# A change to a kernel

A Trainium2 kernel in raw Bass. Each change is traced through the code before it is run; then its result is given, and at the end why.

## The inputs

From the reference program:

~~~python
kernel_name = 'mk_prb_d4_jaxref_r8_68fd24'
~~~

The reference program's inputs, by name, type and shape:

~~~text
L0_attn_x: float32 [1, 1024, 256]
L0_attn_wq: float32 [256, 256]
L0_attn_wk: float32 [256, 256]
L0_attn_wv: float32 [256, 256]
L0_attn_wo: float32 [256, 256]
L0_attn_fq1_w: float32 [16, 16]
L0_attn_fq1_b: float32 [16]
L0_attn_fq2_w: float32 [16, 16]
L0_attn_fq2_b: float32 [16]
L0_attn_fk1_w: float32 [16, 16]
L0_attn_fk1_b: float32 [16]
L0_attn_fk2_w: float32 [16, 16]
L0_attn_fk2_b: float32 [16]
L0_attn_norm_w: float32 [16]
L0_ffn_gate_cp: float32 [2033]
L0_ffn_up_cp: float32 [2033]
L0_ffn_down_cp: float32 [2033]
L1_attn_wq: float32 [256, 2048]
L1_attn_wk: float32 [256, 2048]
L1_attn_wv: float32 [256, 2048]
L1_attn_wo: float32 [2048, 256]
L1_ffn_gate_w: float32 [256, 7]
L1_ffn_expert_bias: float32 [7]
L1_ffn_shared_w1: float32 [1, 256, 256]
L1_ffn_shared_w2: float32 [1, 128, 256]
L1_ffn_routed_w1: float32 [7, 256, 256]
L1_ffn_routed_w2: float32 [7, 128, 256]
L2_attn_Wi: float32 [256, 256]
L2_attn_Wf: float32 [256, 256]
L2_attn_Wg: float32 [256, 256]
L2_attn_Wo: float32 [256, 256]
L2_attn_g_norm_weight: float32 [256]
L2_ffn_weight: float32 [256, 256]
L2_ffn_bias: float32 [256]
L3_attn_W_in: float32 [256, 256]
L3_attn_b_in: float32 [256]
L3_attn_W_gx: float32 [8, 32, 16]
L3_attn_b_gx: float32 [8, 16]
L3_attn_W_ga: float32 [8, 32, 16]
L3_attn_b_ga: float32 [8, 16]
L3_attn_a_real: float32 [128]
L3_attn_a_imag: float32 [128]
L3_attn_W_out: float32 [256, 256]
L3_attn_b_out: float32 [256]
L3_ffn_w_gate_up: float32 [2048, 256]
L3_ffn_w_proj: float32 [256, 1024]
~~~

## The kernel

This version passes the check below. Parts that the changes do not touch are left out, as marked.

~~~python
import numpy as np
from contextlib import ExitStack
import concourse.bass as bass
from concourse import mybir
F32 = mybir.dt.float32
F32R = mybir.dt.float32r
BF16 = mybir.dt.bfloat16
U8 = mybir.dt.uint8
I32 = mybir.dt.int32
ALU = mybir.AluOpType
ACT = mybir.ActivationFunctionType
AX = mybir.AxisListType
P = 128
T, D = 1024, 256
NT = T // P
KD = D // P
BW = 512
NB = T // BW
TPB = BW // P
# ... lines 20 to 23 left out
NI = I0 // P
N_CTRL = int(I0 * D / 128.9)
SPB = I0 * D // P
WIN = 5
POW = 4
SPR = WIN * POW
SPG = 32
SPH = 3 * SPG
# ... lines 32 to 43 left out
SPLIT = H1 - 2
assert LEAD < CAP <= 2 * LEAD and SLOTS < T and 2 * CAP <= BW and ROUNDS // 2 + 1 < SPLIT - 2
# ... lines 46 to 52 left out
TWO_PI = float(np.float32(6.2831845))
TINY = 2.0 ** -100
RING3 = 6
AHEAD = 9
TERN = (2 * I0 * D + D * I0) // P
TG = TERN // GRP
BF16_1E8 = (1 + 44 / 128) * 2.0 ** -27
EPS3 = 2.0 ** -23
# ... lines 61 to 66 stand in the diff
C_PAR = 768
C_OFF = 770
C_32ND = 771
C_COS = 772
A_Q, A_K, A_V, A_O = 0, 512, 1024, 1536
A_BD = 2048
A_COL = A_BD + 4 * P
# ... lines 74 to 80 left out
def build(nc, dram, out):
    ctx = ExitStack()
    with ctx:
        def sb(name, cols, dt=F32, parts=P):
            return ctx.enter_context(nc.sbuf_tensor(name, [parts, cols], dt))
        def sem(name):
            return ctx.enter_context(nc.semaphore(name))
        x = sb("x", NT * D)[:, :].rearrange("p (t d) -> p t d", t=NT)
        xT = sb("xT", KD * T)[:, :].rearrange("p (k t) -> p k t", k=KD)
# ... lines 90 to 97 left out
        minus_half = sb("minus_half", TPB)[:, :]
        small = sb("small", 64)[:, :]
# ... lines 100 to 103 left out
        with nc.sbuf_tensor("arena0", [P, ARENA0], F32) as arena0:
# ... lines 105 to 109 left out
        arena = sb("arena", ARENA)
# ... lines 111 to 113 left out
        ps = [ctx.enter_context(nc.psum_tensor(f"bank{b}", [P, BW], F32))[:, :] for b in range(8)]
# ... lines 115 to 130 left out
        bank_full = [sem(f"bank{b}_full") for b in range(8)]
# ... lines 132 to 143 left out
        def groups(ready, *shape):
            if not shape:
                return group(ready)
            return [groups(ready, *shape[1:]) for _ in range(shape[0])]
        def first(n):
            return isinstance(n, int) and n == 0
        def step(ins, done):
            ins.then_inc(done, 1)
            counts[done] = counts.get(done, 0) + 1
            return counts[done]
        x_loaded, const_loaded, spline_loaded, mask_loaded = (
            sem("x_loaded"), sem("const_loaded"), sem("spline_loaded"), sem("mask_loaded"))
        lA_loaded, lB_loaded, lD_loaded, bias2_loaded, raw_loaded = (
            sem("lA_loaded"), sem("lB_loaded"), sem("lD_loaded"), sem("bias2_loaded"), sem("raw_loaded"))
        dve_done, act_done, pool_done = sem("dve_done"), sem("act_done"), sem("pool_done")
        ln_var, ln_inv, xn_ready, xT_ready, x_added = (
            sem("ln_var"), sem("ln_inv"), sem("xn_ready"), sem("xT_ready"), sem("x_added"))
        spl_x, spl_first, spl_done = sem("spl_x"), sem("spl_first"), sem("spl_done")
        raw0_ready, v0_ready, f2_ready, f1_ready = (
            sem("raw0_ready"), sem("v0_ready"), sem("f2_ready"), sem("f1_ready"))
        kpar_ready, ktok_ready, st_ready, kv_read, kvbd_ready = (
            sem("kpar_ready"), sem("ktok_ready"), sem("st_ready"), sem("kv_read"), sem("kvbd_ready"))
        silu_ready, hid_ready, osq_ready, ostd_ready, on_ready, vpar_clear, vpar_ready, eps_ready = (
            sem("silu_ready"), sem("hid_ready"), sem("osq_ready"), sem("ostd_ready"), sem("on_ready"),
            sem("vpar_clear"), sem("vpar_ready"), sem("eps_ready"))
        w16_cast, tern_sum, tern_signs, tern_ready, wT3_ready = (
            sem("w16_cast"), sem("tern_sum"), sem("tern_signs"), sem("tern_ready"), sem("wT3_ready"))
        cs_loaded, wqk_loaded, wv_loaded, wo_loaded = (
            sem("cs_loaded"), sem("wqk_loaded"), sem("wv_loaded"), sem("wo_loaded"))
        aff_ready, score_ready, wsel_ready, wcol_ready, topk = (
            sem("aff_ready"), sem("score_ready"), sem("wsel_ready"), sem("wcol_ready"), sem("topk"))
        rope_half, qk_ready, v1_ready, smax_ready, exp_done, rinv_ready, prob_ready, pT_ready, oT1_ready = (
            sem("rope_half"), sem("qk_ready"), sem("v1_ready"), sem("smax_ready"), sem("exp_done"),
            sem("rinv_ready"), sem("prob_ready"), sem("pT_ready"), sem("oT1_ready"))
        esilu_ready, ehid_ready = sem("esilu_ready"), sem("ehid_ready")
        id16_ready, ln3_ready, b2q_ready, beats_clear = (
            sem("id16_ready"), sem("ln3_ready"), sem("b2q_ready"), sem("beats_clear"))
        bw_ready, bwT_ready, gate2_ready, scan_in, scan_sq, ms2_ready, std2_ready, z2_ready = (
            sem("bw_ready"), sem("bwT_ready"), sem("gate2_ready"), sem("scan_in"), sem("scan_sq"),
            sem("ms2_ready"), sem("std2_ready"), sem("z2_ready"))
        xh_ready, gate3_ready, cplx, cplx_act, col3, h3_ready, hsq_ready, hsq_used, ms3_ready, std3_ready, rst_loaded = (
# ... lines 185 to 190 stand in the diff
        win3_hi, win3_split, hid3_hi, hid3_split, hid3_used = (
            sem("win3_hi"), sem("win3_split"), sem("hid3_hi"), sem("hid3_split"), sem("hid3_used"))
        hre3_ready = sem("hre3_ready")
        bias2_added, hsq_kept = sem("bias2_added"), sem("hsq_kept")
        bias3_loaded, bias3_added = sem("bias3_loaded"), sem("bias3_added")
        affT_ready = sem("affT_ready")
        xT1_kept, cos_done = sem("xT1_kept"), sem("cos_done")
        xT_hi, wqk_hi, wqk_split, wo_hi, wo_split, raw_kept, oT1_hi = (
            sem("xT_hi"), sem("wqk_hi"), sem("wqk_split"), sem("wo_hi"), sem("wo_split"), sem("raw_kept"), sem("oT1_hi"))
        eprod_ready, ehid_hi = sem("eprod_ready"), sem("ehid_hi")
        idx_ready, rows_cleared, scattered, xg_loaded, combined = (
            sem("idx_ready"), sem("rows_cleared"), sem("scattered"), sem("xg_loaded"), sem("combined"))
        gathered = [sem(f"gathered{q}") for q in range(2 * NB)]
        xg_act, xg_dve, y_act, y_dve, y_stored = sem("xg_act"), sem("xg_dve"), sem("y_act"), sem("y_dve"), sem("y_stored")
        wr_loaded, rsilu_ready, rhid_ready = sem("wr_loaded"), sem("rsilu_ready"), sem("rhid_ready")
        w1s_loaded, w1s_hi, w1s_split, w2s_loaded, w2s_hi, w2s_split = (
            sem("w1s_loaded"), sem("w1s_hi"), sem("w1s_split"), sem("w2s_loaded"), sem("w2s_hi"), sem("w2s_split"))
        out_done = sem("out_done")
# ... lines 209 to 220 left out
        V = [m.cols(SPB) for _ in range(3)]
# ... lines 222 to 229 left out
        win, phase = [Carve(arena0, m.at + n * SPB).cols(SPB) for n in range(2)]
# ... lines 231 to 236 left out
        kpar = [m.grid(KD, T) for _ in range(2)]
# ... lines 238 to 240 left out
        hid0 = m.grid(NI, T)
# ... lines 242 to 244 left out
        vflat = [m.cols(2 * VP) for _ in range(2)]
# ... lines 246 to 248 left out
        def by_chunk(at):
            return zone[:, at:at + NI * T].rearrange("p (c w) -> p c w", c=NI)[:, :, 0:BW]
# ... lines 251 to 267 left out
        wqk = m.cols(2 * KD * DH)
        wqk2 = [z.cols(2 * KD * DH) for _ in range(2)]
# ... lines 270 to 320 left out
        c3 = [m.cols(T) for _ in range(15)]
# ... lines 322 to 347 left out
        for _ in range(NB):
# ... lines 349 to 374 left out
        for b in range(8):
            uses[b] += PER_HEAD[b] * SPLIT
        counts[x_added] += 4 * SPLIT
# ... lines 378 to 381 left out
        before = list(uses)
        left_by = [(v1_ready, 2 * SPLIT + 3), (v1_ready, 2 * SPLIT + 4), (smax_ready, 4 * SPLIT + 1), (smax_ready, 4 * SPLIT + 2)]
# ... lines 384 to 390 left out
        for b in range(8):
            uses[b] += PER_HEAD[b] * (H1 - SPLIT) - (b in (2, 3))
        counts[x_added] += 4 * (H1 - SPLIT)
# ... lines 394 to 398 left out
        g_xT[2], g_gate2 = [None] * NB, [[[None] * NB for _ in range(KD)] for _ in range(3)]
# ... lines 400 to 414 left out
        UNITS = NB * NI
# ... lines 416 to 427 left out
        g_out3[1], g_out3[2] = group(x_added, FIRST[0]), group(x_added, FIRST[1])
        g_down3[1] = [group(x_added, SUMS[3]), group(x_added, SUMS[0])]
        g_out3[3] = group(x_added, FIRST[2])
        def given_back(sem_of, n, last_of_block):
            b, q = divmod(n, NI)
            return last_of_block[b].full if q == NI - 1 else (sem_of, n + 1 - b)
# ... lines 434 to 442 stand in the diff
            sp.dma_start(lA[:, A_V:A_END], dram["lA"][:, A_V:A_END]).then_inc(lA_rest, 16)
            sp.dma_start(raw3, dram["tern"]).then_inc(raw_loaded, 16)
            sp.dma_start(lB, dram["lB"]).then_inc(lB_loaded, 16)
            sp.dma_start(lD, dram["lD"]).then_inc(lD_loaded, 16)
            sp.dma_start(bias2, dram["bias2"]).then_inc(bias2_loaded, 16)
# ... lines 448 to 451 left out
            sp.dma_start(wqk, dram["qk"][0]).then_inc(wqk_loaded, 16)
            sp.dma_start(cosT, dram["cossin"][:, 0:T]).then_inc(cs_loaded, 16)
            sp.dma_start(sinT, dram["cossin"][:, T:2 * T]).then_inc(cs_loaded, 16)
            sp.dma_start(wv1, dram["wv"][0]).then_inc(wv_loaded, 16)
            sp.dma_start(wo1, dram["wo"][0]).then_inc(wo_loaded, 16)
            sp.dma_start(wr[0], dram["wr"][:, 0:EXP_A]).then_inc(wr_loaded, 16)
            def next_wqk(h):
                sp.wait_ge(wqk_split, h + 1)
                sp.dma_start(wqk, dram["qk"][h + 1]).then_inc(wqk_loaded, 16)
            def next_wo(h):
                sp.wait_ge(wo_split, h + 1)
                sp.dma_start(wo1, dram["wo"][h + 1]).then_inc(wo_loaded, 16)
            def next_wv(pair):
                sp.wait_ge(wv_split, pair + 1)
                sp.dma_start(wv1, dram["wv"][pair + 1]).then_inc(wv_loaded, 16)
# ... lines 467 to 469 left out
            with sp.Fori(0, SPLIT // 2 - 1) as i:
# ... lines 471 to 475 left out
            next_wo(SPLIT - 2)
            next_wqk(SPLIT)
            next_wo(SPLIT - 1)
            sp.wait_ge(scattered, 2 * NT * 16)
            sp.dma_start(xg, xg_rows.rearrange("(t p) d -> p t d", p=P)).then_inc(xg_loaded, 16)
            sp.dma_start(wr[1], dram["wr"][:, EXP_A:]).then_inc(wr_loaded, 16)
            sp.wait_ge(wv_split, H1 // 2)
            sp.dma_start(w1s, dram["w1s"]).then_inc(w1s_loaded, 16)
            sp.wait_ge(wqk_split, H1)
            sp.dma_start(w2s, dram["w2s"]).then_inc(w2s_loaded, 16)
# ... lines 486 to 489 left out
            next_wo(SPLIT)
            sp.wait_ge(*g_wo2[1].ready)
            sp.dma_start(bias3, dram["bias3"]).then_inc(bias3_loaded, 16)
            sp.dma_start(rst3, dram["rst"]).then_inc(rst_loaded, 16)
# ... lines 494 to 498 left out
        def _(pe):
# ... lines 500 to 502 left out
            def stay_busy(g, cols, times):
                reuse(g)
                for _ in range(times):
                    pe.matmul(g.ps[:, 0:cols], ident, const[:, 0:cols], start=True, stop=True)
            def turn_xn(layer, xn, b):
                for k in range(KD):
                    g = g_xT[layer][b][k]
                    reuse(g)
                    for tt in range(TPB):
                        t = b * TPB + tt
# ... lines 513 to 537 left out
            def spline(c):
                pe.wait_ge(spl_x, c + 1)
                for s in range(2):
                    for w in range(3):
                        reuse(g_spl[c][w][s])
                    for w in range(3):
# ... lines 544 to 549 stand in the diff
                if b == 0:
                    pe.wait_ge(lA_loaded, 16)
                pe.wait_ge(xT_ready, KD * (b + 1))
                for mm in range(4):
                    base = (A_Q, A_K)[mm // KD] + (mm % KD) * P
                    wide(g_raw0[mm][b], lambda k: lA[:, base + k * D:base + k * D + P], xT, b)
                spline(b)
            pe.wait_ge(lA_rest, 16)
            for p in range(NT // 2):
                tall(g_v0[p], p, lambda t: [(xT[:, k, tok(t)], lA[:, A_V + k * D:A_V + (k + 1) * D]) for k in range(KD)])
# ... lines 560 to 574 left out
            for mm in range(4):
                for b in range(NB):
                    pe.wait_ge(*g_raw0[mm][b].ready)
# ... lines 578 to 619 left out
            for c in range(NT):
# ... lines 621 to 625 left out
                if c % TPB == 0:
                    pe.wait_ge(gu0_split, 6 + c // TPB * 2)
# ... lines 628 to 666 left out
            def project_qk(h, j, pair=None):
                mm, b = 1 - j % 2, j // 2
                if j == 0:
                    pe.wait_ge(wqk_split, h + 1)
# ... lines 671 to 740 left out
            def head(pair, c, more=True, more_v=True, base=HEAD0, beside=lambda: None):
                h, next_pair = pair * 2 + c, None if c else pair
                if more:
                    project_qk(h + 1, 0, next_pair)
                scores(h, [2])
                if more:
                    project_qk(h + 1, 1, next_pair)
                beside()
                turn_probs(h, 0, base)
                turn_probs(h, 1, base)
                scores(h, [3])
                if more:
                    project_qk(h + 1, 2)
                else:
                    stay_busy(g_wT3[0], BW, 1)
                weigh_values(h, pair, c, 0, base)
                turn_probs(h, 2, base)
                if more:
                    project_qk(h + 1, 3)
                weigh_values(h, pair, c, 1, base)
                turn_probs(h, 3, base)
                weigh_values(h, pair, c, 2, base)
                weigh_values(h, pair, c, 3, base)
                if c and more_v:
                    project_v(pair + 1, 0)
                if more:
                    scores(h + 1, [0, 1])
                for p in range(NT // 2):
                    project_out(h, p)
                    if c and more_v and p < NT // 2 - 1:
                        project_v(pair + 1, p + 1)
# ... lines 772 to 965 left out
            def collect(n):
                b, q = divmod(n, NI)
                if b == 0:
                    pe.wait_ge(*g_gu3[n][1].ready)
                else:
                    pe.wait_ge(hid3_split, n - NI + 1)
                for p, g in enumerate(g_down3[b]):
                    if q == 0:
                        reuse(g)
                    for tt in range(2):
                        if b == 0:
                            last = pe.matmul(g.ps[:, tt * D:(tt + 1) * D], whole3[:, n % RING3, tok(2 * p + tt)], pr_T[:, q, :],
                                             start=(q == 0 and tt == 0), stop=(q == NI - 1 and tt == 1), skip_group_check=True)
                            continue
                        for m, part in enumerate(parts(hid3p)):
                            last = pe.matmul(g.ps[:, tt * D:(tt + 1) * D], part[:, n % RING3, tok(2 * p + tt)], pr_T[:, q, :].bitcast(F32R),
                                             start=(q == 0 and tt == 0 and m == 0), stop=(q == NI - 1 and tt == 1 and m == 1), skip_group_check=True)
                    if q == NI - 1:
                        last.then_inc(g.full_sem, 1)
                if q < NI - 1:
                    last.then_inc(hid3_used, 1)
            def sum_features(b, late):
                g, first_unit = g_sq3[b], b * NI + 4 * late
# ... lines 989 to 996 left out
            def sum_squares(b):
                n, g = (b + 1) * NI - 1, g_ms3[b]
# ... lines 999 to 1001 left out
                for m, (part, weight) in enumerate(((sum3, const[:, C_32ND:C_32ND + 1]), (hsq3[n % RING3], ones[:, 0:1]))):
                    for tt in range(TPB):
                        last = pe.matmul(g.ps[:, tt:tt + 1], part[:, tok(tt)], weight, start=(m == 0 and tt == 0),
                                         stop=(m == 1 and tt == TPB - 1), skip_group_check=True)
# ... lines 1006 to 1010 left out
                for tt in range(2):
                    for k, part in enumerate((hre, him)):
                        last = pe.matmul(g.ps[:, tt * D:(tt + 1) * D], part[:, tok(2 * p + tt)], lD[:, D_OUT + k * D:D_OUT + (k + 1) * D],
                                         start=(k == 0), stop=(k == 1))
                last.then_inc(g.full_sem, 1)
# ... lines 1016 to 1028 stand in the diff
                    if n == NI + 5:
                        sum_features(1, False)
                    collect(n - 3)
            collect(UNITS - 3)
            pe.wait_ge(hre3_ready, 1)
            pe.wait_ge(h3_ready, 1)
            project_h(0)
            collect(UNITS - 2)
            sum_features(1, True)
            project_h(1)
            project_h(2)
            sum_squares(1)
            collect(UNITS - 1)
            project_h(3)
# ... lines 1043 to 1049 stand in the diff
                        g = g_xT[layer][b][k]
                        act.wait_ge(*g.full)
                        act.activation(xT[:, k, b * BW:(b + 1) * BW], g.ps, ACT.Copy).then_inc(g.ready_sem, 1)
            def first_cubics(c, after=lambda w: None):
                for w in range(3):
                    g = g_spl[c][w][0]
# ... lines 1056 to 1062 left out
            def round_x0(b):
                act.wait_ge(xT_ready, KD * (b + 1))
                for k in range(KD):
                    act.activation(x0p[0][:, k, b * BW:(b + 1) * BW].bitcast(F32R), xT[:, k, b * BW:(b + 1) * BW], ACT.Copy).then_inc(x0_hi, 1)
# ... lines 1067 to 1074 left out
            for b in range(NB):
                keep_xT(0, [b])
                for mm in range(4):
                    g = g_raw0[mm][b]
# ... lines 1079 to 1095 left out
            for n, (kind, b, half) in enumerate(g_f):
# ... lines 1097 to 1100 left out
                if kind == 0:
                    act.activation(f2s[:, n % 2, :], g.ps, ACT.Identity, scale=DK0 ** -0.5, bias=small[:, 8:9]).then_inc(g.ready_sem, 1)
                else:
                    act.activation(f2s[:, n % 2, :], g.ps, ACT.Identity, bias=lA[:, A_COL + 3:A_COL + 4]).then_inc(g.ready_sem, 1)
# ... lines 1105 to 1116 left out
            act.wait_ge(act_done, k)
            act.activation(small[:, 2:3], small[:, 1:2], ACT.Ln, bias=ones[:, 0:1]).then_inc(ln3_ready, 1)
# ... lines 1119 to 1135 left out
            for p, g in enumerate(g_sum0):
                act.wait_ge(*g.full)
                act.activation(kvbd[:, 2 * p:2 * p + 2, :], g.ps.rearrange("p (t d) -> p t d", t=2), ACT.Sqrt,
                               scale=1.0 / DK0, bias=small[:, 10:11]).then_inc(g.ready_sem, 1)
            for b in range(NB):
                for k in range(KD):
# ... lines 1142 to 1144 left out
                    act.activation(xT[:, k, at], g.ps, ACT.Copy).then_inc(xT1_kept, 1)
# ... lines 1146 to 1169 left out
            def round_wqk(h):
# ... lines 1171 to 1173 left out
                act.activation(wqk2[0].bitcast(F32R), wqk, ACT.Copy).then_inc(wqk_hi, 1)
# ... lines 1175 to 1178 left out
            def head(pair, c, more=True, more_v=True, base=HEAD0):
                h = pair * 2 + c
                for g in range(4):
                    act.wait_ge(smax_ready, h * 4 + (g + 1))
                    for t in (2 * g, 2 * g + 1):
                        lo = P if t == 0 else 0
                        last = act.activation(S1[:, t, lo:], S1[:, t, lo:], ACT.Exp, scale=-1.0, bias=nmax[:, t:t + 1], accum_out=rsum[:, t:t + 1])
                    last.then_inc(exp_done, 1)
                    if more and g == 1:
                        keep_raw(h + 1, 0)
                    if g == 2:
                        if more:
                            keep_raw(h + 1, 1)
                        keep_pT(h, 0, base)
                        keep_pT(h, 1, base)
                round_wo(h, base)
                if more_v and not c:
                    round_wv(pair + 1)
                if more:
                    keep_raw(h + 1, 2)
                keep_pT(h, 2, base)
                if more:
                    keep_raw(h + 1, 3)
                keep_oT(h, 0, base)
                keep_pT(h, 3, base)
                keep_oT(h, 1, base)
                if more_v:
                    round_wqk(h + 2)
                    if c:
                        keep_v(pair + 1)
            round_wqk(0)
            round_wv(0)
            for b in range(NB):
                act.wait_ge(*g_affT[b].full)
                act.activation(affT[:, b * BW:(b + 1) * BW], g_affT[b].ps[0:ER, :], ACT.Sigmoid, bias=lB[0:ER, B_BIAS:B_BIAS + 1]).then_inc(g_affT[b].ready_sem, 1)
# ... lines 1214 to 1256 left out
            def keep_ternary(ns):
                for n in ns:
# ... lines 1259 to 1263 left out
                    else:
                        act.activation(pr_T[:, :, (n - 4) * P:(n - 3) * P].bitcast(F32R), ps16.rearrange("p (q d) -> p q d", q=NI), ACT.Copy).then_inc(g.ready_sem, 1)
# ... lines 1266 to 1270 left out
            for b in range(NB):
                at = slice(b * BW, (b + 1) * BW)
                for half in range(KD):
# ... lines 1274 to 1276 left out
                    act.activation(fneg[:, half, at], g.ps, ACT.Sigmoid, scale=-1.0).then_inc(g.ready_sem, 1)
# ... lines 1278 to 1288 left out
            def silu_of(n):
                g = g_gu3[n][0]
                act.wait_ge(*g.full)
                if n >= 2:
                    act.wait_ge(hid_ready, NI * NB + n - 1)
                act.activation(silu3[:, n % 2, :], g.ps, ACT.Silu).then_inc(g.ready_sem, 1)
            def gates3(b):
                for n in (1, 0):
                    g = g_gate3[b][n]
                    act.wait_ge(*g.full)
                    act.activation(c3[2 + n][:, b * BW:(b + 1) * BW], g.ps, ACT.Tanh, scale=0.5, bias=small[:, 11 + n:12 + n]).then_inc(g.ready_sem, 1)
            for b in range(NB):
# ... lines 1301 to 1304 left out
                if b:
                    silu_of(1)
                for half in range(KD):
                    g = g_xh3[b][half]
                    act.wait_ge(*g.full)
                    act.activation(c3[half][:, b * BW:(b + 1) * BW], g.ps, ACT.Identity, bias=lD[:, D_COL + half:D_COL + half + 1]).then_inc(g.ready_sem, 1)
                if b == 0:
                    silu_of(0)
                gates3(b)
            act.wait_ge(*g_gate3[1][1].ready)
            act.activation(c3[4], c3[3], ACT.Exp, scale=small[:, 4:5], bias=small[:, 4:5])
            act.activation(c3[5], c3[3], ACT.Exp, scale=small[:, 5:6], bias=small[:, 5:6]).then_inc(cplx_act, 1)
            def keep_hidden(n):
                act.wait_ge(*g_gu3[n][1].ready)
                if n >= RING3:
                    b, q = divmod(n - RING3, NI)
                    act.wait_ge(*((hsq_used, b + 1) if q < 4 else g_sq3[b].full if q < NI - 1 else g_ms3[b].full))
                act.activation(hsq3[n % RING3], whole3[:, n % RING3, :] if n < NI else hid3[:, n % 4, :], ACT.Square).then_inc(hsq_ready, 1)
                if n < NI:
                    return
                act.wait_ge(*given_back(hid3_used, n - RING3, [g[1] for g in g_down3]))
                act.activation(hid3p[0][:, n % RING3, :].bitcast(F32R), hid3[:, n % 4, :], ACT.Copy).then_inc(hid3_hi, 1)
# ... lines 1327 to 1332 stand in the diff
            act.activation(c3[3], c3[5], ACT.Square, scale=-1.0, bias=ones[:, 0:1]).then_inc(cplx_act, 1)
            k = step(act.activation(c3[9], c3[8], ACT.Abs), act_done)
# ... lines 1335 to 1350 stand in the diff
            silu_of(5)
            keep_hidden(4)
            silu_of(6)
            act.wait_ge(cplx, 4)
            k = step(act.activation(c3[3], c3[10], ACT.Ln, scale=8.0), act_done)
            act.wait_ge(act_done, k)
            act.activation(c3[3], c3[3], ACT.Exp, scale=-0.5).then_inc(cplx_act, 1)
            keep_hidden(5)
            silu_of(7)
            keep_hidden(6)
            silu_of(8)
            keep_hidden(7)
            keep_sum(0)
            for n in range(9, UNITS):
                silu_of(n)
# ... lines 1366 to 1370 left out
        def _(dve):
            def chain(ins):
                dve.wait_ge(dve_done, step(ins, dve_done))
            def after(k):
                dve.wait_ge(dve_done, k)
            def measure(tiles):
                for t in tiles:
                    step(dve.bn_stats(stats[:, t, :], x[:, t, :]), dve_done)
            def normalise(layer, xn, b, meanwhile=lambda: None):
                after(counts[dve_done])
                for t in range(b * TPB, (b + 1) * TPB):
                    k = step(dve.bn_aggr(mv[:, t, :], stats[:, t, :]), dve_done)
                after(k)
                inv = slice(b * TPB, (b + 1) * TPB)
                dve.tensor_scalar(lnw[:, inv], mv[:, inv, 1], EPS, None, ALU.add).then_inc(ln_var, 1)
                meanwhile()
                dve.wait_ge(ln_inv, NB * layer + b + 2)
                for t in range(b * TPB, (b + 1) * TPB):
                    dve.tensor_scalar(xn[:, t, :], x[:, t, :], mv[:, t, 0:1], lnw[:, t:t + 1], ALU.subtract, ALU.mult).then_inc(xn_ready, 1)
            def add_pair(g, p):
                dve.wait_ge(*g.full)
                dve.tensor_tensor(x[:, 2 * p:2 * p + 2, :], x[:, 2 * p:2 * p + 2, :],
# ... lines 1393 to 1400 stand in the diff
            normalise(0, xn0, 1)
            dve.wait_ge(spline_loaded, 48)
            for c in range(SPB // BW):
                at = slice(c * BW, (c + 1) * BW)
                dve.tensor_tensor(win[0:SPH, at], win[0:SPH, at], phase[0:SPH, at], ALU.mult).then_inc(spl_x, 1)
            def second_cubics(c):
# ... lines 1407 to 1411 left out
            def sum_ternary(n):
                dve.wait_ge(w16_cast, n + 1)
                return step(dve.tensor_reduce(tern_s[:, n * I0 // GRP:(n + 1) * I0 // GRP], tern_part(n), AX.X, ALU.add,
# ... lines 1415 to 1422 left out
            dve.tensor_scalar(small[:, 8:9], lA[:, A_COL + 1:A_COL + 2], DK0 ** -0.5, None, ALU.mult).then_inc(b2q_ready, 1)
# ... lines 1424 to 1429 left out
            for n, (kind, b, half) in enumerate(g_f):
# ... lines 1431 to 1434 left out
                bias = A_COL + 2 * kind
                dve.scalar_tensor_tensor(out=dst, in0=g.ps, scalar=lA[:, bias:bias + 1], in1=f2s[:, n % 2, :],
# ... lines 1437 to 1445 left out
            dve.memset(small[:, 7:8], float(np.pi / 2))
            dve.memset(small[:, 9:10], TINY)
            dve.memset(small[:, 10:11], EPS).then_inc(eps_ready, 1)
            k1 = step(dve.tensor_scalar(small[:, 3:4], lD[:, D_COL + 4:D_COL + 5], 0.0, None, ALU.max), dve_done)
            dve.tensor_scalar(small[:, 11:13], lD[:, D_COL + 2:D_COL + 4], 0.5, None, ALU.mult)
            k2 = step(dve.tensor_scalar(small[:, 6:7], lD[:, D_COL + 5:D_COL + 6], float(1 / (4 * np.pi)), None, ALU.mult), dve_done)
            areal = lD[:, D_COL + 4:D_COL + 5]
            dve.scalar_tensor_tensor(out=small[:, 0:1], in0=areal, scalar=-1.0, in1=areal, op0=ALU.mult, op1=ALU.max).then_inc(col3, 1)
# ... lines 1454 to 1497 left out
            dve.tensor_scalar(small[:, 5:6], small[:, 3:4], -8.0, None, ALU.mult).then_inc(col3, 1)
# ... lines 1499 to 1514 left out
            for n in range(NB * KD):
# ... lines 1516 to 1519 left out
                dve.tensor_tensor(xT1[1][:, k, at].bitcast(F32R), g.ps, xT1[0][:, k, at], ALU.subtract).then_inc(g.ready_sem, 1)
# ... lines 1521 to 1550 left out
            def rest_of_oT(h, b):
                dve.wait_ge(oT1_hi, h * 2 + (b + 1))
                at = slice(b * BW, (b + 1) * BW)
                dve.tensor_tensor(oT1[1][:, at].bitcast(F32R), ps[6 + b], oT1[0][:, at], ALU.subtract).then_inc(oT1_ready, 1)
# ... lines 1555 to 1593 left out
            def add_rows(t):
                dve.wait_ge(gathered[t // TPB], 2 * TPB * 16)
# ... lines 1596 to 1600 left out
            def nothing():
                pass
            def head(h, more=True, choose=(nothing,) * 4, base=HEAD0, last=False, beside=nothing):
                for g in (2, 3):
                    row_max(h, g, base)
                    if more:
                        rotate(h + 1, g - 2)
                    if g == 2:
                        beside()
                choose[0]()
                if more:
                    rotate(h + 1, 2)
                    rotate(h + 1, 3)
                if last:
                    x_is(4 * h + base["added"])
                    for t in range(2):
                        add_rows(t)
                dve.wait_ge(exp_done, h * 4 + 4)
                dve.reciprocal(rinv, rsum).then_inc(rinv_ready, 1)
                for b in range(NB):
                    rest_of_oT(h, b)
                    if last and b == 0:
                        for t in range(2, TPB):
                            add_rows(t)
                if more:
                    row_max(h + 1, 0, base)
                    row_max(h + 1, 1, base)
                choose[1]()
                dve.wait_ge(rinv_ready, h + 1)
                for p in range(4):
                    if p == 3:
                        choose[2]()
                    if last:
                        if p >= 2:
                            add_rows(2 * p)
                            add_rows(2 * p + 1)
                        dve.wait_ge(combined, 4 * p + 4)
                    add_head(h, p, base)
                    if last:
                        x_is(4 * h + base["added"] + p + 1)
                        measure((2 * p, 2 * p + 1))
                        if p % 2:
                            normalise(2, xn2, p // 2)
                choose[3]()
# ... lines 1645 to 1652 left out
            for o in range(ER):
                if o:
                    k = step(dve.tensor_tensor(beats[:, o, :, 0:o], aff[:, :, o:o + 1].to_broadcast([P, NT, o]), aff[:, :, 0:o], ALU.is_gt), dve_done)
                if o < ER - 1:
                    k = step(dve.tensor_tensor(beats[:, o, :, o + 1:], aff[:, :, o:o + 1].to_broadcast([P, NT, ER - 1 - o]), aff[:, :, o + 1:], ALU.is_ge), dve_done)
# ... lines 1658 to 1660 left out
            step(dve.tensor_tensor(score, aff, picked, ALU.mult), dve_done)
            chain(dve.tensor_scalar(rank, picked, 1.0, None, ALU.subtract))
# ... lines 1663 to 1671 left out
                dve.tensor_copy(sT[:, at], g.ps[0:ER, :]).then_inc(topk, 1)
            with dve.Fori(0, ROUNDS // 4) as i:
                head(i * 2, choose=(lambda: take_eight(i * 4), nothing, nothing, nothing))
                head(i * 2 + 1, choose=(lambda: take_eight(i * 4 + 1), lambda: take_eight(i * 4 + 2),
                                        lambda: find_eight(i * 4 + 3), lambda: strike_eight(i * 4 + 3)))
            head(ROUNDS // 2 - 1, choose=(lambda: take_eight(ROUNDS - 2), lambda: take_eight(ROUNDS - 1), nothing, nothing))
# ... lines 1678 to 1685 stand in the diff
                dve.tensor_copy(xgT[:, k, BW:2 * BW], g.ps).then_inc(g.ready_sem, 1)
            def routed_product(e):
                g = g_r1[e]
                dve.wait_ge(*g.full)
                dve.wait_ge(rsilu_ready, e + 1)
                dve.tensor_tensor(rhid[e % 3], g.ps[:, 0:CAP], rhid[e % 3], ALU.mult).then_inc(g.ready_sem, 1)
# ... lines 1692 to 1699 left out
            step(dve.tensor_scalar(bw_alpha, bw_alpha, 1.0 / D, None, ALU.mult), dve_done)
            chain(dve.tensor_scalar(bwt, bw, 0.0, 2.0, ALU.is_ge, ALU.mult))
            for o in range(KD):
                k = step(dve.tensor_scalar(bwt[:, o, :], bwt[:, o, :], -1.0, bw_alpha[:, o:o + 1], ALU.add, ALU.mult), dve_done)
            after(k)
            chain(dve.tensor_tensor(bwt, bwt, bw, ALU.subtract))
# ... lines 1706 to 1714 left out
            for b in range(NB):
                at = slice(b * BW, (b + 1) * BW)
                dve.wait_ge(ehid_hi, b + 1)
                dve.tensor_tensor(shid2[1][:, at].bitcast(F32R), ehid[:, b, :], shid2[0][:, at], ALU.subtract).then_inc(ehid_ready, 1)
# ... lines 1719 to 1722 left out
            head(SPLIT, base=HEAD1, beside=add_shared)
            head(H1 - 1, more=False, base=HEAD1, last=True)
# ... lines 1725 to 1736 left out
            def mean_square2(b):
                dve.wait_ge(*g_ms2[b].full)
                dve.tensor_scalar(ms2[:, 0, b * TPB:(b + 1) * TPB], g_ms2[b].ps[:, 0:TPB], 1.0 / D, EPS, ALU.mult, ALU.add).then_inc(g_ms2[b].ready_sem, 1)
# ... lines 1740 to 1755 left out
            def rest_of_xT3(b):
                for k in range(KD):
                    g, at = g_xT[3][b][k], slice(b * BW, (b + 1) * BW)
                    dve.wait_ge(xT_hi, NB * KD + KD * b + k + 1)
                    dve.tensor_tensor(xT3[1][:, k, at].bitcast(F32R), g.ps, xT3[0][:, k, at], ALU.subtract).then_inc(g.ready_sem, 1)
# ... lines 1761 to 1777 left out
            def rest_of_hidden(n):
                dve.wait_ge(hid3_hi, n - NI + 1)
                dve.tensor_tensor(hid3p[1][:, n % RING3, :].bitcast(F32R), hid3[:, n % 4, :], hid3p[0][:, n % RING3, :], ALU.subtract).then_inc(hid3_split, 1)
            def hidden(n):
                g1, g = g_gu3[n]
                dve.wait_ge(*g.full)
                dve.wait_ge(*g1.ready)
                if n < NI:
                    if n >= RING3:
                        dve.wait_ge(hsq_ready, n - RING3 + 1)
                        dve.wait_ge(hid3_used, n - RING3 + 1)
                    dve.tensor_tensor(whole3[:, n % RING3, :], g.ps, silu3[:, n % 2, :], ALU.mult).then_inc(g.ready_sem, 1)
                    return
                if n >= NI + 4:
                    dve.wait_ge(hid3_split, n - NI - 3)
                dve.tensor_tensor(hid3[:, n % 4, :], g.ps, silu3[:, n % 2, :], ALU.mult).then_inc(g.ready_sem, 1)
                if n > NI:
                    rest_of_hidden(n - 1)
            def whole(dst, src):
                return dve.tensor_scalar(dst, src, ROUND, ROUND, ALU.add, ALU.subtract)
            def times(dst, a, b):
                return step(dve.tensor_tensor(dst, a, b, ALU.mult), dve_done)
            def mean_square(b):
                g = g_ms3[b]
                dve.wait_ge(*g.full)
                dve.tensor_scalar(ms3[:, 0, b * TPB:(b + 1) * TPB], g.ps[:, 0:TPB], 1.0 / I0, EPS3, ALU.mult, ALU.add).then_inc(g.ready_sem, 1)
# ... lines 1804 to 1808 left out
            hidden(0)
# ... lines 1810 to 1813 left out
            def gate_inputs(b):
                at = slice(b * BW, (b + 1) * BW)
                dve.wait_ge(*g_gate3[b][0].ready)
                for part in (xr, xi):
                    k = step(dve.scalar_tensor_tensor(out=part[:, at], in0=gx[:, at], scalar=1.0, in1=part[:, at], op0=ALU.add, op1=ALU.mult), dve_done)
                return k
            for b in range(NB):
                at = slice(b * BW, (b + 1) * BW)
                dve.wait_ge(*g_gate3[b][1].ready)
                chain(dve.tensor_scalar(tau[:, at], ga[:, at], small[:, 6:7], small[:, 6:7], ALU.mult, ALU.add))
                step(dve.tensor_tensor_scan(theta[:, at], rst3[:, at], tau[:, at], 0.0, ALU.mult, ALU.add), dve_done)
                chain(whole(c3[8][:, at], tau[:, at]))
                turned = dve.tensor_tensor(c3[8][:, at], tau[:, at], c3[8][:, at], ALU.subtract)
                if b < NB - 1:
                    step(turned, dve_done)
                    dve.wait_ge(*g_xh3[0][KD - 1].ready)
                    gate_inputs(0)
                    hidden(1)
                else:
                    turned.then_inc(cplx, 1)
            chain(whole(turns[:, 0, :], chunks[:, :, CH - 1]))
            chain(dve.tensor_tensor(turns[:, 1, :], chunks[:, :, CH - 1], turns[:, 0, :], ALU.subtract))
            chain(dve.tensor_tensor_scan(turns[:, 2, :], ones[:, 0:NCH], turns[:, 1, :], 0.0, ALU.mult, ALU.add))
            chain(dve.tensor_tensor(turns[:, 3, :], turns[:, 2, :], turns[:, 1, :], ALU.subtract))
            chain(whole(turns[:, 4, :], turns[:, 3, :]))
            chain(dve.tensor_tensor(turns[:, 3, :], turns[:, 3, :], turns[:, 4, :], ALU.subtract))
# ... lines 1840 to 1853 stand in the diff
            hidden(4)
            gr, gi, sn, cn = c3[2], c3[7], c3[13], c3[14]
            dve.wait_ge(cplx_act, 5)
            after(kg)
            times(gr, xr, cn)
            times(c3[6], xi, sn)
            after(ki)
            dve.wait_ge(cplx_act, 6)
            dve.scalar_tensor_tensor(out=c3[10], in0=c3[10], scalar=1.0, in1=c3[9], op0=ALU.add, op1=ALU.add).then_inc(cplx, 1)
            hidden(5)
# ... lines 1864 to 1866 left out
            step(dve.tensor_tensor(gr, gr, c3[6], ALU.add), dve_done)
            chain(dve.tensor_tensor(gi, gi, c3[12], ALU.subtract))
            dve.wait_ge(cplx, 4)
            hidden(6)
# ... lines 1871 to 1875 left out
            hidden(7)
            after(k)
            step(dve.tensor_tensor(xr, xr, c3[9], ALU.subtract), dve_done)
            chain(dve.tensor_tensor(xi, xi, c3[12], ALU.add))
            dve.wait_ge(cplx_act, 7)
            k = times(xr, xr, root)
            hidden(8)
            after(k)
            step(dve.tensor_tensor_scan(c3[6], mag, xr, 0.0, ALU.mult, ALU.add), dve_done)
            mean_square(0)
            hidden(9)
# ... lines 1887 to 1890 left out
            k = step(dve.tensor_tensor_scan(c3[12], mag, xi, 0.0, ALU.mult, ALU.add), dve_done)
            hidden(10)
# ... lines 1893 to 1895 left out
            hidden(11)
            after(k)
            dve.tensor_tensor(c3[5], c3[5], c3[9], ALU.subtract).then_inc(hre3_ready, 1)
            times(c3[10], c3[6], sn)
            hidden(12)
# ... lines 1901 to 1903 left out
            for n in range(13, UNITS):
                hidden(n)
# ... lines 1906 to 1914 left out
        def _(pool):
            def chain(ins):
                pool.wait_ge(pool_done, step(ins, pool_done))
            def inverse_deviation(layer, b):
                pool.wait_ge(ln_var, NB * layer + b + 1)
                pool.tensor_tensor(lnw[:, b * TPB:(b + 1) * TPB], lnw[:, b * TPB:(b + 1) * TPB], minus_half, ALU.pow).then_inc(ln_inv, 1)
# ... lines 1921 to 1937 left out
            def rest_of_x0(b):
                for k in range(KD):
                    pool.wait_ge(x0_hi, KD * b + k + 1)
                    rest([t[:, k, b * BW:(b + 1) * BW] for t in x0p], xT[:, k, b * BW:(b + 1) * BW]).then_inc(x0_split, 1)
# ... lines 1942 to 1954 left out
            for n in range(6):
# ... lines 1956 to 1960 left out
                chain(pool.tensor_tensor(t0, t0, t1, ALU.subtract))
                chain(pool.tensor_tensor(t0, t0, tern_group(1, n), ALU.mult))
                chain(pool.tensor_tensor(t0, t0, w, ALU.subtract))
# ... lines 1964 to 1975 left out
            def rest_of_wqk(h):
                pool.wait_ge(wqk_hi, h + 1)
                rest(wqk2, wqk).then_inc(wqk_split, 1)
# ... lines 1979 to 1986 left out
            rest_of_wqk(0)
            rest_of_wv(0)
            turn_qk(0, range(4))
            rest_of_wqk(1)
# ... lines 1991 to 1994 left out
            def fetch_rows(ns):
                for n in ns:
                    pool.indirect_dma_start(got[n // NT][n % NT], None, y_rows, bass.IndirectOffsetOnAxis(idx[:, n:n + 1], 0),
                                            bounds_check=SLOTS, oob_is_err=False).then_inc(gathered[n % NT // TPB], 16)
# ... lines 1999 to 2003 left out
            with pool.Fori(0, SPLIT // 2 - 2) as i:
                for c in range(2):
                    beside_head(i * 2 + c)
                    rest_of_wqk(i * 2 + (c + 2))
                    if c == 0:
                        rest_of_wv(i + 1)
            SENDS = {SPLIT - 3: (range(0, 3), range(3, 5)), SPLIT - 2: (range(5, 8), range(8, 10)), SPLIT - 1: (range(10, 14), range(14, 16))}
            for h in range(SPLIT - 4, SPLIT):
                if h == SPLIT - 3:
                    pool.wait_ge(rows_cleared, 32)
                    pool.wait_ge(idx_ready, 1)
# ... lines 2015 to 2021 stand in the diff
            rest(w1s2, w1s).then_inc(w1s_split, 1)
            pool.wait_ge(w2s_hi, 1)
            rest(w2s2, w2s).then_inc(w2s_split, 1)
            pool.wait_ge(y_stored, ER * 32)
            fetch_rows(range(0, TPB))
            turn_qk(H1 - 1, (0,), HEAD1)
            fetch_rows(range(NT, NT + TPB - 1))
            turn_qk(H1 - 1, (1,), HEAD1)
            rest_of_wo(SPLIT)
            turn_qk(H1 - 1, (2, 3), HEAD1)
            fetch_rows(range(NT + TPB - 1, NT + TPB))
            fetch_rows(range(TPB, NT))
            rest_of_wo(H1 - 1)
            fetch_rows(range(NT + TPB, 2 * NT))
# ... lines 2036 to 2043 left out
            def inverse_root2(b):
                mine = slice(b * TPB, (b + 1) * TPB)
# ... lines 2046 to 2058 left out
            for b in range(NB):
                mine = slice(b * TPB, (b + 1) * TPB)
# ... lines 2061 to 2065 left out
def spline_plan():
# ... lines 2067 to 2076 left out
    choose = [[1, 0, 0, 0], [1, 1, 0, 0], [1, 2, 1, 0], [1, 3, 3, 1]]
    basis = np.zeros((SPH, 2, P))
# ... lines 2079 to 2086 left out
def kernel(**inputs):
# ... lines 2088 to 2094 left out
    win, phase = [], []
    for name, order in (("gate", order_gu), ("up", order_gu), ("down", order_dn)):
        cp = a[f"L0_ffn_{name}_cp"]
        win.append(np.repeat(cp[points[:, order]], POW, axis=0))
        phase.append(np.tile(phi[order][None] ** np.arange(POW)[:, None], (WIN, 1)))
# ... lines 2100 to 2158 left out
    dram = {k[3:]: nc.dram_tensor(k, v.shape, mybir.dt.from_np(v.dtype), kind="ExternalInput").ap()
# ... lines 2160 to 2164 left out
~~~

## The check

Each version is built for the chip and then run in the instruction-level simulator with its race detector on. The run must end, and the outputs must be finite and agree with the reference within bounds. A version can fail by a data race, a semaphore race, a deadlock, NaN or inf, wrong values, a read of memory that it has not written, or a refusal by the build. The simulator fills memory that was never written with NaN and refuses most reads of bytes that still belong to an earlier tile.

## Change 1, to the kernel above

~~~diff
--- before.py
+++ after.py
@@ -61,6 +61,7 @@
 ARENA0 = 40430
 ARENA, ZONE = 22500, 17930
 ARENA1 = 28120
+WARM = 8
 EARLY = 2 * P + 3 * SPB + SPB // 2
 ALL = slice(None)
 C_ID, C_CAUSAL, C_BD, C_WIN, C_ONE = 0, 128, 256, 384, 640
@@ -185,6 +186,7 @@
             sem("xh_ready"), sem("gate3_ready"), sem("cplx"), sem("cplx_act"), sem("col3"), sem("h3_ready"),
             sem("hsq_ready"), sem("hsq_used"), sem("ms3_ready"), sem("std3_ready"), sem("rst_loaded"))
         held, x_rest, lA_rest = sem("held"), sem("x_rest"), sem("lA_rest")
+        x_second, xT_clear = sem("x_second"), sem("xT_clear")
         x0_hi, x0_split, gu0_hi, gu0_split = sem("x0_hi"), sem("x0_split"), sem("gu0_hi"), sem("gu0_split")
         osq_summed = sem("osq_summed")
         qk_full, v_full, wv_hi, wv_split = sem("qk_full"), sem("v_full"), sem("wv_hi"), sem("wv_split")
@@ -434,9 +436,11 @@
         block = ctx.enter_context(nc.Block())
         @block.sync
         def _(sp):
-            sp.dma_start(x[:, 0:TPB, :], dram["x"][:, 0:TPB, :]).then_inc(x_loaded, 16)
+            sp.dma_start(x[:, 0:2, :], dram["x"][:, 0:2, :]).then_inc(x_loaded, 16)
+            sp.dma_start(x[:, 2:TPB, :], dram["x"][:, 2:TPB, :]).then_inc(x_second, 16)
             sp.dma_start(x[:, TPB:NT, :], dram["x"][:, TPB:NT, :]).then_inc(x_rest, 16)
             sp.dma_start(lA[:, 0:A_V], dram["lA"][:, 0:A_V]).then_inc(lA_loaded, 16)
+            sp.dma_start(phase[0:SPH, :], dram["phase"]).then_inc(spline_loaded, 16)
             sp.dma_start(win[0:SPH, :], dram["win"]).then_inc(spline_loaded, 16)
             sp.dma_start(basis[0:SPH, :], dram["basis"]).then_inc(spline_loaded, 16)
             sp.dma_start(smask4, dram["smask"]).then_inc(mask_loaded, 16)
@@ -544,6 +548,9 @@
                         mine = slice(w * SPG, (w + 1) * SPG)
                         pe.matmul(g_spl[c][w][s].ps, basis[mine, s * P:(s + 1) * P], win[mine, c * BW:(c + 1) * BW],
                                   start=True, stop=True).then_inc(g_spl[c][w][s].full_sem, 1)
+            pe.wait_ge(xT_clear, 1)
+            for _ in range(WARM):
+                pe.matmul(g_raw0[0][0].ps, xT[:, 0, 0:P], xT[:, 0, 0:BW], start=True, stop=True)
             pe.wait_ge(const_loaded, 16)
             for b in range(NB):
                 turn_xn(0, xn0, b)
@@ -1016,13 +1023,15 @@
             for n in range(2, UNITS):
                 hidden_of(n)
                 if n < AHEAD:
+                    if n == 3:
+                        collect(0)
                     if n >= 3:
-                        collect(n - 3)
+                        collect(n - 2)
                     if n == 6:
                         sum_features(0, False)
                 elif n == AHEAD:
                     sum_features(0, True)
-                    for m in range(n - 3, NI):
+                    for m in range(n - 2, NI):
                         collect(m)
                     sum_squares(0)
                 elif n > NI + 2:
@@ -1043,7 +1052,6 @@
         @block.scalar
         def _(act):
             act.dma_start(const, dram["const"]).then_inc(const_loaded, 16)
-            act.dma_start(phase[0:SPH, :], dram["phase"]).then_inc(spline_loaded, 16)
             def keep_xT(layer, blocks=range(NB)):
                 for b in blocks:
                     for k in range(KD):
@@ -1327,6 +1335,8 @@
             def keep_sum(b):
                 act.wait_ge(*g_sq3[b].full)
                 act.activation(sum3, g_sq3[b].ps, ACT.Copy).then_inc(g_sq3[b].ready_sem, 1)
+            silu_of(2)
+            silu_of(3)
             act.wait_ge(cplx, 1)
             act.activation(c3[10], c3[8], ACT.Sin, scale=TWO_PI).then_inc(cplx_act, 1)
             act.wait_ge(cplx_act, 1)
@@ -1335,16 +1345,14 @@
             act.wait_ge(act_done, k)
             act.activation(c3[11], c3[9], ACT.Sin, scale=-TWO_PI, bias=small[:, 7:8]).then_inc(cplx_act, 1)
             keep_hidden(0)
-            silu_of(2)
             act.wait_ge(cplx, 2)
             act.activation(c3[13], c3[7], ACT.Sin, scale=TWO_PI)
             k = step(act.activation(c3[12], c3[7], ACT.Abs), act_done)
             act.wait_ge(act_done, k)
             act.activation(c3[14], c3[12], ACT.Sin, scale=-TWO_PI, bias=small[:, 7:8]).then_inc(cplx_act, 1)
+            silu_of(4)
             keep_hidden(1)
-            silu_of(3)
             keep_hidden(2)
-            silu_of(4)
             act.wait_ge(cplx, 3)
             act.activation(c3[10], c3[10], ACT.Sqrt, bias=small[:, 9:10]).then_inc(cplx_act, 1)
             keep_hidden(3)
@@ -1393,8 +1401,11 @@
                                   g.ps.rearrange("p (t d) -> p t d", t=2), ALU.add).then_inc(g.ready_sem, 1)
             def x_is(value):
                 dve.wait_ge(x_added, value)
+            dve.memset(xT[:, 0, 0:BW], 0.0).then_inc(xT_clear, 1)
             dve.wait_ge(x_loaded, 16)
-            measure(range(TPB))
+            measure(range(2))
+            dve.wait_ge(x_second, 16)
+            measure(range(2, TPB))
             normalise(0, xn0, 0)
             dve.wait_ge(x_rest, 16)
             measure(range(TPB, NT))
@@ -1678,8 +1689,11 @@
             head(ROUNDS // 2, choose=(last_few, weigh_tokens, nothing, nothing))
             head(ROUNDS // 2 + 1)
             find_rows()
+            def rest_of_wqk(h):
+                dve.wait_ge(wqk_hi, h + 1)
+                dve.tensor_tensor(wqk2[1].bitcast(F32R), wqk, wqk2[0], ALU.subtract).then_inc(wqk_split, 1)
             with dve.Fori(ROUNDS // 2 + 2, SPLIT) as h:
-                head(h)
+                head(h, choose=(nothing, lambda: rest_of_wqk(h + 2), nothing, nothing))
             for k in range(KD):
                 g = g_tx[1][k]
                 dve.wait_ge(*g.full)
@@ -1840,14 +1854,14 @@
             chain(dve.tensor_tensor(chunks, chunks, turns[:, 3, :].unsqueeze(2).to_broadcast([P, NCH, CH]), ALU.add))
             chain(whole(c3[12], theta))
             dve.tensor_tensor(theta, theta, c3[12], ALU.subtract).then_inc(cplx, 1)
+            hidden(2)
             kg = gate_inputs(1)
-            hidden(2)
+            hidden(3)
             dve.wait_ge(cplx_act, 2)
             chain(dve.tensor_tensor(c3[8], msq, c3[10], ALU.mult))
             chain(dve.tensor_tensor(c3[9], c3[8], c3[10], ALU.mult))
             dve.wait_ge(cplx_act, 3)
             dve.scalar_tensor_tensor(out=c3[10], in0=c3[9], scalar=4.0, in1=c3[3], op0=ALU.mult, op1=ALU.add).then_inc(cplx, 1)
-            hidden(3)
             step(dve.scalar_tensor_tensor(out=c3[9], in0=c3[9], scalar=2.0, in1=msq, op0=ALU.mult, op1=ALU.subtract), dve_done)
             dve.wait_ge(cplx_act, 4)
             ki = step(dve.scalar_tensor_tensor(out=c3[8], in0=c3[8], scalar=-2.0, in1=c3[11], op0=ALU.mult, op1=ALU.mult), dve_done)
@@ -2015,7 +2029,8 @@
                 early, later = SENDS.get(h, ((), ()))
                 send_rows(early)
                 beside_head(h, between=lambda: send_rows(later))
-                rest_of_wqk(h + 2)
+                if h == SPLIT - 4:
+                    rest_of_wqk(h + 2)
                 if h % 2 == 0:
                     rest_of_wv(h // 2 + 1)
             pool.wait_ge(w1s_hi, 1)
~~~

### Trace

1. Hunks in order.
- `WARM = 8`: a constant. New semaphores `x_second`, `xT_clear`.
- SP: the first x load is split into tiles 0:2 (`x_loaded`) and 2:TPB (`x_second`). The `phase` load moves here from the ACT queue, still on `spline_loaded`.
- PE: waits `xT_clear`, then runs 8 matmuls from `xT[:, 0, ...]` into `g_raw0[0][0].ps`.
- PE layer 3: `collect(n - 3)` becomes `collect(n - 2)` for n of 3 to 8, with an extra `collect(0)`; the AHEAD loop starts at `n - 2`.
- ACT: `silu_of(2)` and `silu_of(3)` move before `cplx` 1; `silu_of(4)` moves before `keep_hidden(1)`.
- DVE start: memset of `xT[:, 0, 0:BW]`; statistics split in two.
- DVE heads: a local `rest_of_wqk(h + 2)` as `choose[1]` in the `Fori`.
- DVE layer 3: `hidden(2)` before `gate_inputs(1)`, `hidden(3)` before `cplx_act` 2.
- Pool: `rest_of_wqk(h + 2)` remains only at `h == SPLIT - 4`.

2. x load. `measure(range(2))` follows `x_loaded` 16 and `measure(range(2, TPB))` follows `x_second` 16. TPB is 4, so tiles 0,1 and then 2,3 are covered before `normalise(0, xn0, 0)`. Each semaphore has one 16-step DMA, so neither wait can be filled by the other transfer. Any other waiter on `x_loaded` would be in omitted lines.

3. Spline loads. `phase`, `win` and `basis` give 3 × 16 = 48, and DVE waits 48, the full total. Changing the issuing queue does not alter what 48 means.

4. Warm matmuls. Who writes the operand? DVE's memset writes columns 0:512 of k = 0 over 128 partitions; PE reads 0:128 and 0:512, both inside, after `xT_clear` 1. The output is [128, 512] fp32, exactly one 2 KiB bank. The bank is idle at kernel start, and PE's later users of it are on the same engine.

Can ACT overwrite xT while a warm matmul reads it? ACT writes only after `act.wait_ge(*g.full)`, raised by the xn transposes that PE issues later. The Trainium skill's TensorE page states that MATMULs start and finish in program order, so that full signal follows the warm ones. The memset is ordered before ACT through `xT_clear` and the same chain. The stale zeros in `g_raw0[0][0]` disappear since the real projection starts its own group. Memset and fp32 operands are legal.

5. Who covers each `wqk` rest now? Pool: 0 and 1 at the beginning, then the `Fori` with h = 0..SPLIT-5 gives 2..SPLIT-3, and h = SPLIT-4 gives SPLIT-2. DVE: h from ROUNDS//2+2 to SPLIT-1 gives ROUNDS//2+4 to SPLIT+1 = H1-1. No gap or overlap needs ROUNDS//2 = SPLIT-5.

The definitions of ROUNDS and H1 are left out. The DVE loop `Fori(0, ROUNDS // 4)` covers heads 0..2(ROUNDS//4)-1 and the next is `head(ROUNDS // 2 - 1)`, so ROUNDS//2 is odd. SPLIT is even by the pairs of heads. The assertion `ROUNDS // 2 + 1 < SPLIT - 2` then allows at most SPLIT-5. The handover is exact at that largest value; a smaller odd value would double some heads. Equality is not printed, and this is the main residual risk. With SPLIT = 14 and ROUNDS = 18 it reads: Pool 0..12, DVE 13, 14, 15.

6. Semaphore race on `wqk_split`, now with two incrementing engines? Take SPLIT = 14. Pool's last increment makes 13. DVE's first waits `wqk_hi` 14, from ACT's `round_wqk(13)`, which consumes the load issued by `next_wqk(12)`, which waits `wqk_split` 13. Hence DVE's 14th increment follows Pool's 13th; after that only DVE increments. Ordered, provided the omitted head of `round_wqk` waits for its load.

7. Memory of that move. DVE reads `wqk` and `wqk2[0]` and writes `wqk2[1]`, with the `bitcast(F32R)` form used by `rest_of_xT3`. Reload of `wqk` waits `wqk_split`. PE's reading of the previous `wqk2[1]` must precede: the printed `pool` version also waited only for `wqk_hi`, so the protecting wait lies in ACT's omitted lines 1171-1173; the DVE wait is on the same value and inherits it. Later Pool writes of `w2s2` come after SP's `wqk_split` H1, the load and `w2s_hi`, so DVE's last write is upstream.

8. Deadlock at DVE `choose[1]`? In head h it waits `wqk_hi` h+3, from ACT's `round_wqk(h + 2)` at the end of ACT head h, behind `keep_oT(h, 1)` and `keep_pT(h, 3, base)`. Those need PE's `weigh_values` and `turn_probs`, which precede `project_out` in PE's order. PE's `project_out` may wait on DVE's `add_head`, yet ACT reaches `round_wqk` without it; `keep_v`, which interleaves with project_out, comes afterwards. DVE has already done `rest_of_oT` and both `row_max(h + 1, ...)`.

The load comes from `next_wqk(h + 1)`, waiting `wqk_split` h+2, made in DVE head h-1 (or by Pool at the handover). SP's preceding `next_wo(h - 1)` needs Pool's work beside head h-1. First trip h = 11: load 13 needs split 13, Pool at h = 10. Last trip h = 13: load 15 needs split 15, DVE head 12. PE's `project_qk(h + 1, 0)` waits h+2, one head earlier too. No cycle in the printed lines.

9. Removed Pool waits. For h of SPLIT-3 to SPLIT-1 Pool no longer waits `wqk_hi`. `rest_of_wv`, `w1s_hi` and `w2s_hi` have waits of their own; the buffer waits of `beside_head` and `turn_qk` are left out and cannot be judged.

10. PE collect, with NI = 8 and UNITS = 16. n=3: collect 0 and 1; n=4: 2; n=8: 6; n=9: `range(7, 8)` gives 7; n=11: collect(8). Each exactly once. `g_down3[0]` still begins at n=3, so its `reuse` position is unchanged. `hid3_used` comes earlier, which `hidden(6)` (needs 1) and `hidden(7)` (needs 2) allow.

11. Layer-3 cycle test. ACT's `silu_of(2)` needs `hidden(0)`; `silu_of(3)` needs `hidden(1)`. DVE does `hidden(1)` from `silu_of(1)` and the first block's gates, all earlier on ACT, so the advance before `cplx` 1 is free. PE's `hidden_of(3)` precedes `collect(1)`. DVE's `hidden(2)`, `hidden(3)` then come before its `cplx_act` 2 wait and need only silus 2 and 3, already ahead of the Sin.

`silu_of(4)` follows `cplx` 2, raised before `hidden(2)`, and it needs `hidden(2)`. DVE's `hidden(4)` comes after `cplx_act` 4, before 5. PE n=5 passes after `collect(2)`. n=6 wants `hidden(4)` and hsq of units 0..3; ACT's `keep_hidden(3)` follows `cplx` 3, which DVE raises before `hidden(4)`. n=8 wants `hidden(6)`, whose silu and full signal precede. n=9 wants `hidden(7)` and `keep_hidden(7)`, before `mean_square(0)` and `hidden(9)`. It closes.

12. Hazards of the reorder. `silu3[n % 2]` is guarded by the hidden(n-2) wait. `kg` still precedes `after(kg)`, and `hidden` does not step `dve_done`. `cplx` (1 to 4) and `cplx_act` (1 to 7) keep their order of increments, since silus raise neither.

13. Forecast: no fault is met in the printed lines. The riskiest new access is DVE's write of `wqk2[1]`, closed by `dve.wait_ge(wqk_hi, h + 1)` with SP's wait on `wqk_split`. The remaining doubt is the omitted values of ROUNDS and SPLIT, where a mismatch would give a race, and the hidden waits of Pool. The version is expected to pass.

Verdict before the run: it passes the check (chance of passing: 80 in 100).

### Result

The version failed with a data race.

~~~text
RaceCondition: Single-core race (core 0)
WRITE(arena) without proper synchronization with prior op READ(arena) which is Activation instruction #552, but this WRITE is only synchronized with Activation instructions through #550.
Prior Instruction I-4109 : ACT Activation out=[dt.float32@arena_set+11264:[[22500, 128], [1, 1024]]] in=[dt.float32@arena_set+10240:[[22500, 128], [1, 1024]], 0, 1, 0] func=ActivationFunctionType.Abs  update:S[act_done]++1
Current Instruction I-5666 : DVE TensorTensor wait:S[cplx_act]>=2 out=[dt.float32@arena_set+10240:[[22500, 128], [1, 1024]]] in=[dt.float32@arena_set+7168:[[22500, 128], [1, 1024]], dt.float32@arena_set+12288:[[22500, 128], [1, 1024]]] op=AluOpType.mult  update:S[dve_done]++1
~~~

## Trying a fix

The message: DVE's `dve.tensor_tensor(c3[8], msq, c3[10], ALU.mult)` writes arena offset 10240, `c3[8]`, which ACT's `Abs` (#552) still reads; DVE's wait `cplx_act` 2 reaches only #550, the Sin into `c3[10]`. `Square` (#551) raises 3, `Abs` raises only `act_done`, the Sin into `c3[11]` raises 4. Before the change `silu_of(2)` stood behind that Sin, and DVE's `hidden(2)`, waiting for that silu, ordered the write. Moving `silu_of(2)` and `silu_of(3)` ahead of `cplx` 1 removed this cover. The next product writes `c3[9]`, read by the `c3[11]` Sin: the same slip. A repair must put both reads before both writes: waiting for 4 does so and leaves the silus early.

~~~diff
--- before.py
+++ after.py
@@ -1858,5 +1858,5 @@
             kg = gate_inputs(1)
             hidden(3)
-            dve.wait_ge(cplx_act, 2)
+            dve.wait_ge(cplx_act, 4)
             chain(dve.tensor_tensor(c3[8], msq, c3[10], ALU.mult))
             chain(dve.tensor_tensor(c3[9], c3[8], c3[10], ALU.mult))
~~~

Count 4 comes from the Sin into `c3[11]`, which ACT issues after waiting for the `Abs`, so both reads precede DVE's writes of `c3[8]` and `c3[9]`. That Sin needs only `cplx` 1 and `act_done`, both raised without this DVE wait, so no cycle arises. DVE's later waits for 3 and 4 become redundant and harmless. The remaining risk is another ordering that the moved silus or earlier collects lent to left-out lines; none shows in print. Chance of passing: 88 in 100.

The patched version passed the check.

The run confirms that count 4 clears the reported race and that the build and values hold; the patched version was not run on a chip. It cures the fault: both ACT reads now precede both DVE writes. It gives up the overlap of the `c3[8]` product with the Sin into `c3[11]`, which that product alone did not need to await, and keeps all of the change. So the try's "must put both reads before both writes" asks too much: each write needs only the ACT accesses of its own slot behind it. The try's "needs only `cplx` 1 and `act_done`" is also too narrow: the Sin into `c3[11]` stands behind `silu_of(2)` and `silu_of(3)` too, which wait for their matmuls and for `hidden(0)` and `hidden(1)`. DVE issues both of these before the changed wait, so they close no cycle.

## Why change 1 failed

The deciding rule is on the Trainium skill's architecture page: engines are ordered only by semaphores, and unsynced access to the same memory is a real hazard. A count raised by a compute instruction covers that instruction and what its engine finished earlier, not a reader issued later. On a chip the values could come out wrong, depending on timing (not run).

The trace in hindsight. Step 11 is false where it says that "the advance before `cplx` 1 is free", and step 12 is incomplete. Step 11 noted that `hidden(2)` and `hidden(3)` "need only silus 2 and 3, already ahead of the Sin", the very fact that breaks the order, and tested it only for a cycle. Step 12, headed hazards of the reorder, covered `silu3`, `kg` and the semaphore counts but no `c3` slot. What it says of the order of the `cplx_act` increments holds, but that order does not show which ACT reads a count covers.

Listing which ACT reads each `cplx_act` value covers, beside the slots that DVE overwrites after its wait, would have shown it: `Abs` is counted on `act_done`, which DVE's printed code never waits on.

Step 5's doubt about ROUNDS and SPLIT was not the fault: the patched version keeps that handover. Step 13's "no fault is met in the printed lines" was false as well: the ACT reads and the DVE writes are all printed.

To carry over. When an instruction is moved earlier on one engine, list the buffers whose reuse on another engine was ordered only by a wait on that instruction, and check that another order remains, such as a wait that, directly or through a chain of waits, counts an increment raised by the last access that must come first or, where that access is a compute instruction, by a later compute instruction or explicit drain of its engine.
